# A change to a kernel

A Trainium2 kernel in raw Bass. Each change is traced through the code before it is run; then its result is given, and at the end why.

## The inputs

The reference program's inputs, by name, type and shape:

~~~text
L0_attn_x: float32 [4, 512, 128]
L0_attn_w_qkv: float32 [128, 384]
L0_attn_w_proj: float32 [128, 128]
L0_ffn_Wg: float32 [8, 128, 128]
L0_ffn_Wu: float32 [8, 128, 128]
L0_ffn_Wd: float32 [8, 128, 128]
L0_ffn_Wr: float32 [128, 8]
L0_ffn_temperature: float32 [1]
L1_attn_Wq: float32 [128, 128]
L1_attn_bq: float32 [128]
L1_attn_Wk: float32 [128, 128]
L1_attn_bk: float32 [128]
L1_attn_Wv: float32 [128, 128]
L1_attn_bv: float32 [128]
L1_attn_Wo: float32 [128, 128]
L1_attn_bo: float32 [128]
L1_ffn_router_w: float32 [32, 128]
L1_ffn_router_bias: float32 [32]
L1_ffn_gate_w: float32 [32, 128, 128]
L1_ffn_up_w: float32 [32, 128, 128]
L1_ffn_down_w: float32 [32, 128, 128]
L1_ffn_sgate_w: float32 [512, 128]
L1_ffn_sup_w: float32 [512, 128]
L1_ffn_sdown_w: float32 [128, 512]
~~~

## The kernel

This version passes the check below.

~~~python
import math
from contextlib import ExitStack, contextmanager
import numpy as np
import concourse.bass as bass
from concourse import mybir
F32 = mybir.dt.float32
F32R = mybir.dt.float32r
U32 = mybir.dt.uint32
ALU = mybir.AluOpType
ACT = mybir.ActivationFunctionType
AX = mybir.AxisListType.X
P = 128
class Track:
    def __init__(self, sem, step=1):
        self.sem, self.step = sem, step
        self.base, self.local, self.per_iter, self.i = 0, 0, None, None
    def now(self):
        if self.i is None:
            return self.sem, self.base + self.local
        return self.sem, self.i * self.per_iter + (self.base + self.local)
    def mark(self, instruction):
        instruction.then_inc(self.sem, self.step)
        self.local += self.step
        return self.now()
def need(engine, *values):
    for sem, value in values:
        if sem is not None and not (isinstance(value, int) and value <= 0):
            engine.wait_ge(sem, value)
def skew(n, *stages):
    for t in range(n + len(stages) - 1):
        for k, stage in enumerate(stages):
            if 0 <= t - k < n:
                stage(t - k)
@contextmanager
def loop(nc, count, marks):
    with nc.Fori(0, count) as i:
        for t, n in marks.items():
            t.base, t.local, t.per_iter, t.i = t.base + t.local, 0, n * t.step, i
        yield i
        wrong = {t.sem.name: t.local // t.step for t, n in marks.items() if t.local != n * t.step}
        assert not wrong, f"marks per iteration: {wrong}"
        for t in marks:
            t.base, t.local, t.i = t.base + count * t.per_iter, 0, None
def build(nc, a, out):
    B, S, D = a["x"].shape
    T = B * S
    NT = T // P
    TB = S // P
    GW = 4 * P
    NG = T // GW
    PE, DVE, SCL, POOL, SP = nc.tensor, nc.vector, nc.scalar, nc.gpsimd, nc.sync
    with ExitStack() as ctx:
        tracks = {}
        def sb(name, shape, dt=F32):
            return ctx.enter_context(nc.sbuf_tensor(name, shape, dt))
        def track(name, step=1):
            if name not in tracks:
                tracks[name] = Track(ctx.enter_context(nc.semaphore(name)), step)
            return tracks[name]
        for name in LOOP_TRACKS:
            t = track(name, 16 if "load" in name else 1)
            SP.sem_inc(t.sem, t.step)
            t.local = t.step
        nc.all_engine_barrier()
        bank = [ctx.enter_context(nc.psum_tensor(f"bank{n}", [P, 512], F32)) for n in range(8)]
        x = sb("x", [P, NT, D])
        xn = sb("xn", [P, NT, D])
        xnT = sb("xnT", [P, T])
        ident = sb("ident", [P, P])
        ident2 = sb("ident2", [P, 64])
        headmask = sb("headmask", [P, 16])
        blockones = sb("blockones", [P, P])
        iota_e = sb("iota_e", [P, 32])
        stats = sb("stats", [P, NT, 6])
        mv = sb("mv", [P, NT, 2])
        rstd = sb("rstd", [P, NT])
        s_x = track("x_loaded", 16)
        s_w = track("small_loaded", 16)
        s_c = track("const_pool")
        s_cv = track("const_dve")
        xr = a["x"].rearrange("b (t p) d -> p (b t) d", p=P)
        s_x.mark(SP.dma_start(x[:, :, :], xr))
        def load(name, shape, src):
            t = sb(name, shape)
            s_w.mark(SCL.dma_start(t[:], src))
            return t
        Wr0 = load("Wr0", [D, 8], a["Wr"])
        temp = load("temp", [P, 1], a["temp"].rearrange("(o a) -> o a", o=1).broadcast_to([P, 1]))
        wqkv = load("wqkv", [D, 3 * D], a["wqkv"])
        wproj = load("wproj", [D, D], a["wproj"])
        Wr1 = load("Wr1", [D, 32], a["WrT"])
        rbias = load("rbias", [P, 32], a["rbias"].rearrange("(o a) -> o a", o=1).broadcast_to([P, 32]))
        wq1, wk1, wv1, wo1 = (load(n, [D, D], a[n]) for n in ("Wq", "Wk", "Wv", "Wo"))
        bq1, bk1 = (load(n, [D, 1], a[n].rearrange("(d o) -> d o", o=1)) for n in ("bq", "bk"))
        bv1, bo1 = (load(n, [P, D], a[n].rearrange("(o d) -> o d", o=1).broadcast_to([P, D])) for n in ("bv", "bo"))
        s_c.mark(POOL.memset(ident[:, :], 0.0))
        s_c.mark(POOL.memset(ident2[:, :], 0.0))
        s_c.mark(POOL.memset(headmask[:, :], 1.0))
        s_c.mark(POOL.iota(iota_e[:, :], pattern=[[1, 32]], base=0, channel_multiplier=0,
                           allow_small_or_imprecise_dtypes=True))
        need(POOL, s_c.now())
        s_c.mark(POOL.affine_select(out=ident[:, :], in_=ident[:, :], compare_op=ALU.not_equal, fill=1.0,
                                    base=0, pattern=[[-1, P]], channel_multiplier=1))
        for base in (0, -64):
            s_c.mark(POOL.affine_select(out=ident2[:, :], in_=ident2[:, :], compare_op=ALU.not_equal, fill=1.0,
                                        base=base, pattern=[[-1, 64]], channel_multiplier=1))
            need(POOL, s_c.now())
        s_c.mark(POOL.affine_select(out=headmask[:, :], in_=headmask[:, :], compare_op=ALU.is_ge, fill=0.0,
                                    base=0, pattern=[[-8, 16]], channel_multiplier=1))
        need(POOL, s_c.now())
        s_c.mark(POOL.affine_select(out=headmask[:, :], in_=headmask[:, :], compare_op=ALU.is_ge, fill=0.0,
                                    base=7, pattern=[[8, 16]], channel_multiplier=-1))
        mhalf = sb("mhalf", [P, NT])
        s_c.mark(POOL.memset(mhalf[:, :], -0.5))
        s_cv.mark(DVE.memset(blockones[0:64, 0:64], 1.0))
        s_cv.mark(DVE.memset(blockones[0:64, 64:P], 0.0))
        s_cv.mark(DVE.memset(blockones[64:P, 0:64], 0.0))
        s_cv.mark(DVE.memset(blockones[64:P, 64:P], 1.0))
        need(DVE, s_w.now())
        s_cv.mark(DVE.reciprocal(temp[:, 0:1], temp[:, 0:1]))
        for e in (PE, SCL, DVE):
            need(e, s_c.now(), s_cv.now(), s_w.now(), s_x.now())
        need(POOL, s_cv.now(), s_w.now(), s_x.now())
        s_res = track("x_updated")
        s_ln = {n: track(f"ln_{n}") for n in ("stats", "pow", "norm", "transposed", "evacuated")}
        def layernorm_T(updated, then=lambda g, xT_at: None, banks=(bank[6], bank[7])):
            done, pow_at = [None] * NG, [None] * NG
            def statistics(g):
                ts = range(4 * g, 4 * g + 4)
                need(DVE, updated[g])
                for t in ts:
                    v = s_ln["stats"].mark(DVE.bn_stats(out=stats[:, t, :], in_=x[:, t, :]))
                need(DVE, v)
                for t in ts:
                    v = s_ln["stats"].mark(DVE.bn_aggr(out=mv[:, t, :], in_=stats[:, t, :]))
                need(DVE, v)
                r = rstd[:, 4 * g:4 * g + 4]
                need(POOL, s_ln["stats"].mark(DVE.tensor_scalar(r, mv[:, 4 * g:4 * g + 4, 1], 1e-5, None, ALU.add)))
                pow_at[g] = s_ln["pow"].mark(POOL.tensor_tensor(r, r, mhalf[:, 4 * g:4 * g + 4], ALU.pow))
            def normalise(g):
                need(DVE, pow_at[g])
                if g == 0:
                    need(DVE, s_ln["transposed"].now())
                for t in range(4 * g, 4 * g + 4):
                    v = s_ln["norm"].mark(DVE.tensor_scalar(xn[:, t, :], x[:, t, :], mv[:, t, 0:1], rstd[:, t:t + 1],
                                                            ALU.subtract, ALU.mult))
                b = banks[g % 2]
                need(PE, v, updated[g], done[g - 2] if g > 1 else (None, 0))
                for t in range(4 * g, 4 * g + 4):
                    last = PE.transpose(b[:, t % 4 * P:(t % 4 + 1) * P], xn[:, t, :], ident[:, :])
                need(SCL, s_ln["transposed"].mark(last))
                done[g] = s_ln["evacuated"].mark(SCL.copy(xnT[:, g * GW:(g + 1) * GW], b[:, :]))
            skew(NG, statistics, normalise, lambda g: then(g, done[g]))
            return done
        x_high, x_low = sb("x_high", [P, T], F32R), sb("x_low", [P, T], F32R)
        w_high, w_low = ([sb(f"w_{n}{p}", [P, 2, P], F32R) for p in range(2)] for n in ("high", "low"))
        s_split = track("split")
        s_high = track("x_high_made")
        def split_x(g, xT_at):
            cols = slice(g * GW, (g + 1) * GW)
            need(SCL, xT_at)
            need(POOL, s_high.mark(SCL.copy(x_high[:, cols], xnT[:, cols])))
            return s_split.mark(POOL.tensor_tensor(x_low[:, cols], xnT[:, cols], x_high[:, cols], ALU.subtract))
        wbuf = [sb(f"wbuf{p}", [P, 3, P]) for p in range(2)]
        sg = [sb(f"sg{p}", [P, GW]) for p in range(2)]
        hT = [sb(f"hT{p}", [P, GW]) for p in range(2)]
        wtab = sb("wtab", [P, NT, 32])
        NE = 4
        def expert_loop(E, weights, shared, x_at, logits_read, route, route_steps):
            ld = [track(f"expert_load{p}", 16) for p in range(2)]
            ws = [track(f"expert_split{p}") for p in range(2)]
            gate, up, down = track("expert_gate"), track("expert_up"), track("expert_down")
            silu, hid, acc = track("expert_silu"), track("expert_hidden"), s_res
            psG, psU = bank[0:2], bank[2:4]
            first_row = NE if shared else 0
            def earlier(at, n):
                return at[0], at[1] - n
            def load(row, p):
                need(SP, down.now())
                ld[p].mark(SP.dma_start(wbuf[p][:, :, :], weights[bass.ds(row, 1), :, :, :]
                                        .rearrange("o p k n -> p (o k) n")))
            def split_w(p):
                need(DVE, ld[p].now())
                need(DVE, ws[p].mark(DVE.tensor_copy(w_high[p][:, :, :], wbuf[p][:, 0:2, :])))
                ws[p].mark(DVE.tensor_tensor(w_low[p][:, :, :], wbuf[p][:, 0:2, :], w_high[p][:, :, :], ALU.subtract))
            def product3(ps, p, n, cols):
                PE.matmul(ps, w_high[p][:, n, :], x_high[:, cols], start=True, stop=False)
                PE.matmul(ps, w_high[p][:, n, :], x_low[:, cols], start=False, stop=False)
                return PE.matmul(ps, w_low[p][:, n, :], x_high[:, cols], start=False, stop=True)
            def gate_up(p, g, q, gate_free, up_free, *inputs):
                cols = slice(g * GW, (g + 1) * GW)
                need(PE, gate_free, *inputs)
                gate.mark(product3(psG[q][:, :], p, 0, cols))
                need(PE, up_free)
                up.mark(product3(psU[q][:, :], p, 1, cols))
            def block(i, shared_block=False, first=False, last=False):
                SI, HI, DN, AC = [silu.now()], [hid.now()], [down.now()], [acc.now()]
                pending, ends = None, []
                psO = bank[4:8] if shared_block else bank[4:6]
                def add(m, g, ps, d):
                    need(DVE, d)
                    xg = x[:, 4 * g:4 * g + 4, :]
                    if shared_block:
                        last_add = DVE.scalar_tensor_tensor(out=xg, in0=ps[:, :].rearrange("p (j d) -> p j d", d=D),
                                                            scalar=0.5, in1=xg, op0=ALU.mult, op1=ALU.add)
                    else:
                        for j in range(4):
                            t = 4 * g + j
                            last_add = DVE.scalar_tensor_tensor(
                                out=x[:, t, :], in0=ps[:, j * P:(j + 1) * P], scalar=wtab[:, t, bass.ds(i * NE + m, 1)],
                                in1=x[:, t, :], op0=ALU.mult, op1=ALU.add)
                    AC.append(acc.mark(last_add))
                    ends.append(AC[-1])
                if first:
                    split_w(0)
                    gate_up(0, 0, 0, (None, 0), (None, 0), x_at[0], ws[0].now())
                for s in range(4 * NE):
                    m, g = divmod(s, 4)
                    p, q = m % 2, s % 2
                    G, U = gate.now(), up.now()
                    if first:
                        for _ in range(route_steps[s]):
                            next(route, None)
                    n = s + 1
                    if not (last and n == 4 * NE):
                        inputs = [ws[n // 4 % 2].now()] if n % 4 == 0 else []
                        if first and n < 4:
                            inputs.append(x_at[n])
                        gate_up(n // 4 % 2, n % 4, n % 2, SI[-1], logits_read if first and n == 1 else HI[-1], *inputs)
                    need(SCL, G, HI[-2] if s else earlier(HI[0], 1))
                    SI.append(silu.mark(SCL.activation(sg[q][:, :], psG[q][:, :], ACT.Silu)))
                    need(DVE, SI[-1], U, DN[-2] if s else earlier(DN[0], 1))
                    HI.append(hid.mark(DVE.tensor_tensor(hT[q][:, :], sg[q][:, :], psU[q][:, :], ALU.mult)))
                    ps = psO[g] if shared_block else psO[q]
                    need(PE, HI[-1])
                    if not shared_block:
                        need(PE, AC[s - 1] if s else earlier(AC[0], 1))
                    for j in range(4):
                        flags = (dict(start=m == j == 0, stop=m == j == NE - 1, skip_group_check=True) if shared_block
                                 else dict(start=True, stop=True))
                        last_product = PE.matmul(ps[:, j * P:(j + 1) * P], hT[q][:, j * P:(j + 1) * P], wbuf[p][:, 2, :], **flags)
                    DN.append(down.mark(last_product))
                    if pending:
                        add(*pending)
                    pending = (m, g, ps, DN[-1]) if not shared_block or m == NE - 1 else None
                    if g == 2 and not (last and m == NE - 1):
                        split_w(1 - p)
                    if g == 3 and not (last and m >= NE - 2):
                        load((0 if shared_block else i * NE + first_row) + m + 2, p)
                add(*pending)
                return ends[-NG:]
            load(0, 0)
            load(1, 1)
            if shared:
                block(0, shared_block=True, first=True)
            else:
                block(0, first=True)
            for _ in route:
                pass
            done_blocks = 0 if shared else 1
            blocks = E // NE
            per_block = {gate: 16, up: 16, down: 16, silu: 16, hid: 16, acc: 16, ld[0]: 2, ld[1]: 2, ws[0]: 4, ws[1]: 4}
            if blocks - 1 > done_blocks:
                with loop(nc, blocks - 1 - done_blocks, per_block) as i:
                    block(i)
            return block(blocks - 1, last=True)
        r = {n: sb(f"r_{n}", [P, NT, 32]) for n in ("a", "b", "c", "d")}
        top = sb("top", [P, NT, 8])
        topi = sb("topi", [P, NT, 8], U32)
        topf = sb("topf", [P, NT, 8])
        red = {n: sb(f"red_{n}", [P, NT]) for n in ("a", "b", "c", "d")}
        def chained(tr, engine, instruction):
            v = tr.mark(instruction)
            need(engine, v)
            return v
        def routed_layernorm(W, E, updated):
            x_at, lg = [], []
            def group(g, xT_at):
                need(PE, xT_at, updated[-1])
                for t in range(4 * g, 4 * g + 4):
                    last = PE.matmul(bank[3][:, t * E:(t + 1) * E], xnT[:, t * P:(t + 1) * P], W[:, :], start=True, stop=True)
                lg.append(track("route_logits").mark(last))
                x_at.append(split_x(g, xT_at))
            layernorm_T(updated, group)
            return x_at, lg[-1]
        def bcast(ap2, n):
            return ap2.unsqueeze(2).broadcast_to([P, NT, n])
        ROUTE0 = [24, 100] + [0] * (4 * NE - 2)
        ROUTE1 = [3] * (4 * NE)
        def top_mask(tr, scores, E, k, mask, tmp):
            for t in range(NT):
                v = tr.mark(DVE.max(out=top[:, t, :], in_=scores[:, t, 0:E]))
                if t % 4 == 3:
                    yield
            need(DVE, v)
            for t in range(NT):
                v = tr.mark(DVE.max_index(out=topi[:, t, :], in_max=top[:, t, :], in_values=scores[:, t, 0:E]))
                if t % 4 == 3:
                    yield
            need(DVE, v)
            chained(tr, DVE, DVE.tensor_copy(topf[:, :, :], topi[:, :, :]))
            yield
            io = iota_e[:, 0:E].unsqueeze(1).broadcast_to([P, NT, E])
            for n in range(k):
                dst = mask if n == 0 else tmp
                chained(tr, DVE, DVE.tensor_tensor(dst[:, :, 0:E], io, bcast(topf[:, :, n], E), ALU.is_equal))
                yield
                if n:
                    chained(tr, DVE, DVE.tensor_tensor(mask[:, :, 0:E], mask[:, :, 0:E], tmp[:, :, 0:E], ALU.add))
                    yield
        def ffn0(updated):
            E = 8
            CENTER, LOWER, UPPER = 1.0 / math.e, 0.5 - math.log(4.0 / 3.0), 0.5
            x_at, lg = routed_layernorm(Wr0, E, updated)
            dv, ac = track("route_dve"), track("route_act")
            z, inh, w, fb = (r[n][:, :, 0:E] for n in "abcd")
            ps = bank[3][:, 0:NT * E].rearrange("p (t e) -> p t e", e=E)
            need(DVE, lg)
            c = lambda ins: chained(dv, DVE, ins)
            logits_read = dv.mark(DVE.tensor_scalar(z, ps, temp[:, 0:1], None, ALU.mult))
            need(SCL, logits_read)
            sigmoid_at = ac.mark(SCL.activation(z, z, ACT.Exp, scale=-1.0))
            def route():
                need(DVE, sigmoid_at)
                c(DVE.tensor_scalar(z, z, 1.0, None, ALU.add))
                yield
                c(DVE.reciprocal(inh, z))
                yield
                c(DVE.tensor_scalar(z, inh, CENTER, None, ALU.subtract))
                yield
                c(DVE.tensor_scalar(w, z, -1.0, None, ALU.mult))
                yield
                v = c(DVE.tensor_tensor(z, z, w, ALU.max))
                yield
                need(SCL, v)
                ac.mark(SCL.activation(w, z, ACT.Exp, scale=-10.0))
                v = ac.mark(SCL.activation(fb, z, ACT.Exp, scale=-1.0 / 0.3))
                need(DVE, v)
                c(DVE.tensor_scalar(z, inh, LOWER, None, ALU.is_ge))
                yield
                c(DVE.tensor_tensor(w, w, z, ALU.mult))
                yield
                c(DVE.tensor_scalar(z, inh, UPPER, None, ALU.is_le))
                yield
                c(DVE.tensor_tensor(w, w, z, ALU.mult))
                yield
                c(DVE.tensor_reduce(out=red["a"][:, :], in_=w, axis=AX, op=ALU.add))
                yield
                c(DVE.tensor_scalar(red["a"][:, :], red["a"][:, :], 1e-8, None, ALU.is_lt))
                yield
                c(DVE.tensor_scalar(red["b"][:, :], red["a"][:, :], -1.0, 1.0, ALU.mult, ALU.add))
                yield
                yield from top_mask(dv, r["d"], E, 2, r["a"], r["b"])
                c(DVE.tensor_tensor(fb, fb, z, ALU.mult))
                yield
                c(DVE.tensor_reduce(out=red["c"][:, :], in_=fb, axis=AX, op=ALU.add))
                yield
                c(DVE.tensor_scalar(red["c"][:, :], red["c"][:, :], 1e-8, None, ALU.max))
                yield
                c(DVE.reciprocal(red["c"][:, :], red["c"][:, :]))
                yield
                c(DVE.tensor_tensor(red["c"][:, :], red["c"][:, :], red["a"][:, :], ALU.mult))
                yield
                c(DVE.tensor_tensor(fb, fb, bcast(red["c"][:, :], E), ALU.mult))
                yield
                c(DVE.tensor_tensor(w, w, bcast(red["b"][:, :], E), ALU.mult))
                yield
                c(DVE.tensor_tensor(w, w, fb, ALU.add))
                yield
                c(DVE.tensor_reduce(out=red["c"][:, :], in_=w, axis=AX, op=ALU.add))
                yield
                c(DVE.tensor_scalar(red["c"][:, :], red["c"][:, :], 1e-8, None, ALU.max))
                yield
                c(DVE.reciprocal(red["c"][:, :], red["c"][:, :]))
                yield
                c(DVE.tensor_scalar(red["c"][:, :], red["c"][:, :], 0.5, None, ALU.mult))
                yield
                v = c(DVE.tensor_tensor(wtab[:, :, 0:E], w, bcast(red["c"][:, :], E), ALU.mult))
                yield
            return expert_loop(E, a["ffn0_w"], False, x_at, logits_read, route(), ROUTE0)
        def ffn1(updated):
            E = 32
            x_at, lg = routed_layernorm(Wr1, E, updated)
            dv, ac = track("route_dve"), track("route_act")
            z, w, sc = (r[n][:, :, :] for n in "abd")
            ps = bank[3][:, 0:NT * E].rearrange("p (t e) -> p t e", e=E)
            need(DVE, lg)
            c = lambda ins: chained(dv, DVE, ins)
            logits_read = c(DVE.tensor_tensor(z, ps, rbias[:, :].unsqueeze(1).broadcast_to([P, NT, E]), ALU.add))
            def route():
                c(DVE.tensor_reduce(out=red["a"][:, :], in_=z, axis=AX, op=ALU.max))
                yield
                v = c(DVE.tensor_tensor(z, z, bcast(red["a"][:, :], E), ALU.subtract))
                yield
                need(SCL, v)
                v = ac.mark(SCL.activation(z, z, ACT.Exp))
                need(DVE, v)
                c(DVE.tensor_reduce(out=red["a"][:, :], in_=z, axis=AX, op=ALU.add))
                yield
                c(DVE.reciprocal(red["a"][:, :], red["a"][:, :]))
                yield
                c(DVE.tensor_tensor(sc, z, bcast(red["a"][:, :], E), ALU.mult))
                yield
                yield from top_mask(dv, r["d"], E, 4, r["a"], r["b"])
                c(DVE.tensor_tensor(sc, sc, z, ALU.mult))
                yield
                c(DVE.tensor_reduce(out=red["a"][:, :], in_=sc, axis=AX, op=ALU.add))
                yield
                c(DVE.tensor_scalar(red["a"][:, :], red["a"][:, :], 1e-12, None, ALU.max))
                yield
                c(DVE.reciprocal(red["a"][:, :], red["a"][:, :]))
                yield
                c(DVE.tensor_scalar(red["a"][:, :], red["a"][:, :], 0.5, None, ALU.mult))
                yield
                c(DVE.tensor_tensor(wtab[:, :, 0:E], sc, bcast(red["a"][:, :], E), ALU.mult))
                yield
            return expert_loop(E, a["ffn1_w"], True, x_at, logits_read, route(), ROUTE1)
        H, HD, M = 16, 8, 64
        NK = H // 2
        R = S // M
        qT, kT = sb("qT", [P, T]), sb("kT", [P, T])
        v_sb = sb("v_sb", [P, NT, D])
        klm, qlm = sb("klm", [P, B, M]), sb("qlm", [P, B, M])
        QB, KB = sb("QB", [P, B, H * M]), sb("KB", [P, B, H * M])
        m1 = [sb(f"m1_{p}", [P, NK]) for p in range(2)]
        r1 = sb("r1", [P, NK, 2])
        E3, E3T = sg + [sb("E3_2", [P, GW])], hT
        m3, s3 = sb("m3", [P, B, NK]), sb("s3", [P, B, NK])
        m2, s2, rden = sb("m2", [P, NK]), sb("s2", [P, NK]), sb("rden", [P, B, NK])
        K = [sb(f"K{b}", [P, NK, M]) for b in range(B)]
        KT = sb("KT", [P, NK, M])
        E1 = [sb(f"E1_{p}", [P, H * M]) for p in range(2)]
        E1T = [sb(f"E1T_{p}", [P, NK, P]) for p in range(2)]
        TC = M + HD
        A, Q = ([sb(f"{n}{b}", [P, NK, TC]) for b in range(B)] for n in ("A", "Q"))
        y = [A[b][:, :, M:TC] for b in range(B)]
        A_part = [sb(f"A_part{b}", [P, NK, M]) for b in range(B)]
        y_part = [sb(f"y_part{b}", [P, NK, HD]) for b in range(B)]
        BD = E1T + [e[:, :].rearrange("p (k c) -> p k c", c=P) for e in E1]
        WC = 2 * HD + 2
        WB = sb("WB", [P, B, NK, WC])
        sv = [sb(f"sv{p}", [P, D]) for p in range(2)]
        svT = [sb(f"svT{p}", [P, D]) for p in range(2)]
        HALF = [slice(0, 64), slice(64, P)]
        pe, dv, ac, po = track("attn_pe"), track("attn_dve"), track("attn_act"), track("attn_pool")
        newton = [{n: track(f"newton{b}_{n}") for n in ("pe", "dve", "act")} for b in range(B)]
        def V(ins):
            return chained(dv, DVE, ins)
        def m8(ap2):
            return ap2.unsqueeze(2).broadcast_to([P, NK, M])
        def pv(b):
            return b[:, :].rearrange("p (k m) -> p k m", m=M)
        def pairs(ap2):
            return ap2.unsqueeze(1).broadcast_to([P, NK, M])
        def attn0_constants():
            chained(po, POOL, POOL.memset(WB[:, :, :, :], 0.0))
            need(POOL, po.now())
            chained(po, POOL, POOL.memset(WB[0:64, :, :, 2 * HD:2 * HD + 1], 1.0))
            v = chained(po, POOL, POOL.memset(WB[64:P, :, :, 2 * HD + 1:WC], 1.0))
            for bd in BD:
                v = chained(po, POOL, POOL.memset(bd[:, :, :], 0.0))
            for e in (DVE, SCL, PE):
                need(e, v)
        def attn0(updated):
            xT = layernorm_T(updated)
            for e in (DVE, SCL, PE, POOL):
                need(e, updated[-1])
            q_at, k_at, v_at, QB_at, KB_at, klm_at, proj = ([None] * B for _ in range(7))
            free = {}
            def project(b):
                cols = slice(b * S, (b + 1) * S)
                bq, bk, bv = bank[3 * (b % 2)], bank[3 * (b % 2) + 1], bank[3 * (b % 2) + 2]
                need(PE, xT[b], *free.get(b - 2, ()))
                pq = pe.mark(PE.matmul(bq[:, :], wqkv[:, 0:D], xnT[:, cols], start=True, stop=True))
                pk = pe.mark(PE.matmul(bk[:, :], wqkv[:, D:2 * D], xnT[:, cols], start=True, stop=True))
                for j in range(TB):
                    t = b * TB + j
                    last = PE.matmul(bv[:, j * P:(j + 1) * P], xnT[:, t * P:(t + 1) * P], wqkv[:, 2 * D:3 * D],
                                     start=True, stop=True)
                pvv = pe.mark(last)
                need(SCL, pq)
                q_at[b] = ac.mark(SCL.mul(qT[:, cols], bq[:, :], HD ** -0.5))
                need(DVE, pk)
                k_at[b] = dv.mark(DVE.tensor_copy(kT[:, cols], bk[:, :]))
                need(SCL, pvv)
                v_at[b] = ac.mark(SCL.copy(v_sb[:, b * TB:(b + 1) * TB, :], bv[:, :].rearrange("p (j d) -> p j d", d=D)))
                free[b] = (q_at[b], k_at[b], v_at[b])
            def landmarks(b):
                cols = slice(b * S, (b + 1) * S)
                need(DVE, q_at[b], k_at[b])
                for src, lm in ((qT, qlm), (kT, klm)):
                    dv.mark(DVE.tensor_reduce(out=lm[:, b, :], in_=src[:, cols].rearrange("p (m r) -> p m r", r=R), axis=AX, op=ALU.add))
                need(DVE, dv.now())
                for lm in (qlm, klm):
                    klm_at[b] = dv.mark(DVE.tensor_scalar(lm[:, b, :], lm[:, b, :], 1.0 / R, None, ALU.mult))
                need(DVE, dv.now())
                need(POOL, dv.now())
                hm = headmask[:, :].unsqueeze(2).broadcast_to([P, H, M])
                for eng, tr, lm, dst, at in ((DVE, dv, qlm, QB, QB_at), (POOL, po, klm, KB, KB_at)):
                    at[b] = chained(tr, eng, eng.tensor_tensor(dst[:, b, :].rearrange("p (h m) -> p h m", m=M),
                                                      lm[:, b, :].unsqueeze(1).broadcast_to([P, H, M]), hm, ALU.mult))
            skew(B, project, landmarks)
            Qp = lambda b, k: QB[:, b, k * 2 * M:(k + 1) * 2 * M]
            e3_at, e3T_free, s_free, t_free, sc_at, tr_at, kv_done = {}, {}, {}, {}, {}, {}, {}
            bankK, bank2 = bank[4], bank[5]
            fronts = (q_at[-1], k_at[-1], v_at[-1])
            def scores3(i):
                b, k = divmod(i, NK)
                need(PE, QB_at[b], k_at[b], s_free.get(i - 2, fronts[0]), fronts[1], fronts[2])
                sc_at[i] = pe.mark(PE.matmul(bank[i % 2][:, :], Qp(b, k), kT[:, b * S:(b + 1) * S], start=True, stop=True))
                need(DVE, sc_at[i])
                v = dv.mark(DVE.tensor_reduce(out=m3[:, b, k:k + 1], in_=bank[i % 2][:, :], axis=AX, op=ALU.max, negate=True))
                need(SCL, v, tr_at.get(i - 3, (None, 0)))
                e3_at[i] = s_free[i] = ac.mark(SCL.activation(E3[i % 3][:, :], bank[i % 2][:, :], ACT.Exp,
                                                              bias=m3[:, b, k:k + 1], accum_out=s3[:, b, k:k + 1]))
            def transpose3(i):
                b, k = divmod(i, NK)
                bt = bank[2 + i % 2]
                need(PE, e3_at[i], t_free.get(i - 2, (None, 0)))
                for j in range(TB):
                    last = PE.transpose(bt[:, j * P:(j + 1) * P], E3[i % 3][:, j * P:(j + 1) * P], ident[:, :])
                tr_at[i] = pe.mark(last)
                eng, tr = ((SCL, ac), (DVE, dv))[i % 2]
                need(eng, tr_at[i], kv_done.get(i - 2, (None, 0)))
                cp = SCL.copy(E3T[i % 2][:, :], bt[:, :]) if eng is SCL else DVE.tensor_copy(E3T[i % 2][:, :], bt[:, :])
                t_free[i] = tr.mark(cp)
            def values3(i):
                b, k = divmod(i, NK)
                need(PE, t_free[i])
                for j in range(TB):
                    last = PE.matmul(bankK[:, (b * NK + k) * 16:(b * NK + k + 1) * 16], E3T[i % 2][:, j * P:(j + 1) * P],
                                     v_sb[:, b * TB + j, k * 16:(k + 1) * 16], start=(j == 0), stop=(j == TB - 1))
                kv_done[i] = pe.mark(last)
            k2 = {}
            def kernel2(i):
                b, step = divmod(i, NK)
                kc = K[b]
                if step == 0:
                    need(PE, k2.get("A", fronts[2]), klm_at[b])
                    for k in range(NK):
                        last = PE.matmul(bank2[:, k * M:(k + 1) * M], Qp(b, k), klm[:, b, :], start=True, stop=True)
                    need(DVE, pe.mark(last))
                    V(DVE.tensor_reduce(out=m2[:, :], in_=pv(bank2), axis=AX, op=ALU.max))
                    k2["sub"] = dv.mark(DVE.tensor_tensor(kc[:, :, :], pv(bank2), m8(m2[:, :]), ALU.subtract))
                elif step == 1:
                    need(SCL, k2["sub"])
                    k2["exp"] = ac.mark(SCL.activation(kc[:, :, :], kc[:, :, :], ACT.Exp))
                elif step == 2:
                    need(DVE, k2["exp"])
                    V(DVE.tensor_reduce(out=s2[:, :], in_=kc[:, :, :], axis=AX, op=ALU.add))
                    V(DVE.reciprocal(s2[:, :], s2[:, :]))
                    k2["K"] = dv.mark(DVE.tensor_tensor(kc[:, :, :], kc[:, :, :], m8(s2[:, :]), ALU.mult))
                elif step == 4:
                    need(PE, k2["K"], k2["sub"], k2.get("KT", (None, 0)))
                    k2["sum"] = pe.mark(PE.matmul(bank2[:, :], blockones[:, :], kc[:, :, :], start=True, stop=True))
                    for k in range(NK):
                        for r in HALF:
                            last = PE.matmul(bank[6][r, k * M:(k + 1) * M], kc[r, k, :], ident2[r, :], start=True, stop=True)
                    k2["kt"] = pe.mark(last)
                    need(DVE, k2["sum"])
                    V(DVE.tensor_reduce(out=rden[:, b, :], in_=pv(bank2), axis=AX, op=ALU.max))
                    k2["rden"] = V(DVE.reciprocal(rden[:, b, :], rden[:, b, :]))
                    need(SCL, k2["kt"])
                    k2["KT"] = ac.mark(SCL.copy(KT[:, :, :], pv(bank[6])))
                elif step == 6:
                    need(PE, k2["KT"], k2["rden"])
                    for k in range(NK):
                        for r in HALF:
                            last = PE.matmul(bank2[r, k * M:(k + 1) * M], KT[r, k, :], KT[r, k, :], start=True, stop=True)
                    need(DVE, pe.mark(last))
                    k2["A"] = V(DVE.tensor_tensor(A[b][:, :, 0:M], pv(bank2), m8(rden[:, b, :]), ALU.mult))
                    need(POOL, k2["A"])
                    for h, r in enumerate(HALF):
                        k2["BD"] = po.mark(POOL.tensor_copy(BD[b][r, :, M * h:M * h + M], A[b][r, :, 0:M]))
            skew(B * NK, scores3, lambda i: None, transpose3, values3, kernel2)
            need(DVE, kv_done[B * NK - 1], ac.now())
            V(DVE.reciprocal(s3[:, :, :], s3[:, :, :]))
            kv = bankK[:, :].rearrange("p (g d) -> p g d", d=2 * HD)
            for h, r in enumerate(HALF):
                for b in range(B):
                    y_at = V(DVE.tensor_tensor(A[b][r, :, M:TC], kv[r, b * NK:(b + 1) * NK, HD * h:HD * h + HD],
                                        s3[r, b, :].unsqueeze(2).broadcast_to([64, NK, HD]), ALU.mult))
            need(PE, y_at, k2["BD"])
            need(SCL, y_at, k2["BD"])
            def mat(b, h):
                return bank[b + 4 * h][:, 0:4 * TC].rearrange("p (k c) -> p k c", c=TC)[:, :, 0:M]
            def vec(b, h):
                return bank[b + 4 * h][:, 0:4 * TC].rearrange("p (k c) -> p k c", c=TC)[:, :, M:TC]
            def square(b, X):
                for k in range(NK):
                    c = k % 4 * TC
                    last = PE.matmul(bank[b + 4 * (k // 4)][:, c:c + TC], BD[b][:, k, :], X[:, k, :], start=True, stop=True)
                return newton[b]["pe"].mark(last)
            def times_vectors(b, X):
                for k in range(NK):
                    for r in HALF:
                        c = k % 4 * TC
                        last = PE.matmul(bank[b + 4 * (k // 4)][r, c + M:c + TC], X[r, k, 0:M], X[r, k, M:TC],
                                         start=True, stop=True)
                return newton[b]["pe"].mark(last)
            def block_diagonal(b, X, at):
                need(SCL, at)
                for h, r in enumerate(HALF):
                    last = SCL.copy(BD[b][r, :, M * h:M * h + M], X[r, :, 0:M])
                newton[b]["act"].mark(last)
            def combine(out, in0, scalar, in1, op1):
                return DVE.scalar_tensor_tensor(out=out, in0=in0, scalar=scalar, in1=in1, op0=ALU.mult, op1=op1)
            def newton_step(last_step):
                for b in range(B):
                    need(PE, newton[b]["dve"].now(), newton[b]["act"].now())
                    sq = square(b, A[b])
                    if not last_step:
                        need(SCL, newton[b]["dve"].now())
                        A_part_at = newton[b]["act"].mark(SCL.mul(A_part[b][:, :, :], A[b][:, :, 0:M], 13 / 4))
                    need(DVE, sq)
                    for h in range(2):
                        ks = slice(4 * h, 4 * h + 4)
                        last = combine(Q[b][:, ks, 0:M], A[b][:, ks, 0:M], -3.5, mat(b, h), ALU.add)
                    Q_at = newton[b]["dve"].mark(last)
                    if not last_step:
                        block_diagonal(b, Q[b], Q_at)
                        need(DVE, A_part_at)
                    for h in range(2):
                        ks = slice(4 * h, 4 * h + 4)
                        combine(Q[b][:, ks, M:TC], y[b][:, ks, :], 3.5, vec(b, h), ALU.subtract)
                        last = combine(y_part[b][:, ks, :], y[b][:, ks, :], 13 / 2.75, vec(b, h), ALU.subtract)
                        if not last_step:
                            last = combine(A_part[b][:, ks, :], mat(b, h), -2.75 / 4, A_part[b][:, ks, :], ALU.add)
                    newton[b]["dve"].mark(last)
                for b in range(B):
                    need(PE, newton[b]["dve"].now(), newton[b]["act"].now())
                    need(DVE, times_vectors(b, Q[b]) if last_step else square(b, Q[b]))
                    if not last_step:
                        for h in range(2):
                            ks = slice(4 * h, 4 * h + 4)
                            last = combine(A[b][:, ks, 0:M], mat(b, h), -0.25, A_part[b][:, ks, :], ALU.add)
                        block_diagonal(b, A[b], newton[b]["dve"].mark(last))
                    for h in range(2):
                        ks = slice(4 * h, 4 * h + 4)
                        last = combine(y[b][:, ks, :], y_part[b][:, ks, :], 2.75, vec(b, h), ALU.add)
                    need(DVE, newton[b]["dve"].mark(last))
            for n in range(6):
                newton_step(n == 5)
            for b in range(B):
                need(PE, newton[b]["dve"].now())
                for k in range(NK):
                    for r in HALF:
                        last = PE.matmul(bank[b][r, k * HD:(k + 1) * HD], K[b][r, k, :], A[b][r, k, M:TC], start=True, stop=True)
                need(DVE, pe.mark(last))
                for h, r in enumerate(HALF):
                    WB_at = dv.mark(DVE.scalar_tensor_tensor(
                        out=WB[r, b, :, HD * h:HD * h + HD], in0=bank[b][r, 0:NK * HD].rearrange("p (k d) -> p k d", d=HD),
                        scalar=0.25 ** 6, in1=rden[r, b, :].unsqueeze(2).broadcast_to([64, NK, HD]), op0=ALU.mult, op1=ALU.mult))
            need(PE, dv.now(), *(n["dve"].now() for n in newton))
            e1_at, h_free, c_done, t1_free, sv_done, sv_free, svT_done, svT_ev, pr_done = ({} for _ in range(9))
            def scores1(t):
                b, j = divmod(t, TB)
                need(PE, KB_at[b], q_at[b])
                for h in range(2):
                    i = 2 * t + h
                    need(PE, h_free.get(i - 3, (None, 0)))
                    at = pe.mark(PE.matmul(bank[i % 3][:, :], qT[:, t * P:(t + 1) * P], KB[:, b, h * 512:(h + 1) * 512], start=True, stop=True))
                    need(DVE, at, c_done.get(t - 2, (None, 0)))
                    V(DVE.tensor_reduce(out=m1[h][:, :], in_=pv(bank[i % 3]), axis=AX, op=ALU.max))
                    h_free[i] = dv.mark(DVE.tensor_tensor(E1[t % 2][:, h * 512:(h + 1) * 512].rearrange("p (k m) -> p k m", m=M),
                                                          pv(bank[i % 3]), m8(m1[h][:, :]), ALU.subtract))
                    need(SCL, h_free[i])
                    e1_at[t] = ac.mark(SCL.activation(E1[t % 2][:, h * 512:(h + 1) * 512], E1[t % 2][:, h * 512:(h + 1) * 512], ACT.Exp))
            def transpose1(t):
                need(PE, e1_at[t])
                for h in range(2):
                    need(PE, t1_free.get((t - 1, h), (None, 0)))
                    for k in range(4):
                        last = PE.transpose(bank[3 + h][:, k * P:(k + 1) * P], E1[t % 2][:, (4 * h + k) * P:(4 * h + k + 1) * P], ident[:, :])
                    c_done[t] = pe.mark(last)
                    need(SCL, c_done[t], sv_done.get(t - 2, (None, 0)))
                    t1_free[t, h] = ac.mark(SCL.copy(E1T[t % 2][:, 4 * h:4 * h + 4, :], bank[3 + h][:, :].rearrange("p (k t) -> p k t", t=P)))
            def values1(t):
                b = t // TB
                need(PE, t1_free[t, 1], sv_free.get(t - 1, (None, 0)))
                for k in range(NK):
                    last = PE.matmul(bank[5][:, k * WC:(k + 1) * WC], E1T[t % 2][:, k, :], WB[:, b, k, :], start=True, stop=True)
                sv_done[t] = pe.mark(last)
                o = bank[5][:, 0:NK * WC].rearrange("p (k c) -> p k c", c=WC)
                need(DVE, sv_done[t], svT_done.get(t - 2, (None, 0)))
                V(DVE.reciprocal(r1[:, :, :], o[:, :, 2 * HD:WC]))
                sv_free[t] = dv.mark(DVE.tensor_tensor(sv[t % 2][:, :].rearrange("p (k h d) -> p k h d", h=2, d=HD),
                                                       o[:, :, 0:2 * HD].rearrange("p k (h d) -> p k h d", d=HD),
                                                       r1[:, :, :].unsqueeze(3).broadcast_to([P, NK, 2, HD]), ALU.mult))
            def transpose_sv(t):
                need(PE, sv_free[t], svT_ev.get(t - 1, (None, 0)))
                svT_done[t] = pe.mark(PE.transpose(bank[6][:, 0:P], sv[t % 2][:, :], ident[:, :]))
                need(SCL, svT_done[t], pr_done.get(t - 2, (None, 0)))
                svT_ev[t] = ac.mark(SCL.copy(svT[t % 2][:, :], bank[6][:, 0:P]))
            res = {}
            def output(t):
                need(PE, svT_ev[t], res.get(t - 1, (None, 0)))
                pr_done[t] = pe.mark(PE.matmul(bank[7][:, 0:D], svT[t % 2][:, :], wproj[:, :], start=True, stop=True))
                need(DVE, pr_done[t])
                res[t] = s_res.mark(DVE.tensor_tensor(x[:, t, :], bank[7][:, 0:D], x[:, t, :], ALU.add))
            skew(NT, scores1, transpose1, values1, transpose_sv, output)
            return [res[TB * b + TB - 1] for b in range(B)]
        NW = 2 * S // P - 1
        Ew = [sb(f"Ew{p}", [P, P]) for p in range(3)]
        EwT = [sb(f"EwT{p}", [P, P]) for p in range(2)]
        mw, sw = sb("mw", [P, B * NW]), sb("sw", [P, B * NW])
        bqs = sb("bqs", [P, 1])
        oT = [sb(f"oT{p}", [P, S]) for p in range(2)]
        ORDER = [w for w in range(0, NW, 2)] + [w for w in range(1, NW, 2)]
        def attn1(updated):
            SC = 1.0 / math.sqrt(8.0)
            xT = layernorm_T(updated)
            for e in (DVE, SCL, PE, POOL):
                need(e, updated[-1])
            vw = QB
            V(DVE.tensor_scalar(bqs[:, :], bq1[:, :], SC, None, ALU.mult))
            need(SCL, dv.now())
            q_at, k_at, v_at = ([None] * B for _ in range(3))
            def project(b):
                cols = slice(b * S, (b + 1) * S)
                need(PE, xT[b])
                if b:
                    need(PE, q_at[b - 1], k_at[b - 1])
                pq = pe.mark(PE.matmul(bank[0][:, :], wq1[:, :], xnT[:, cols], start=True, stop=True))
                pk = pe.mark(PE.matmul(bank[1][:, :], wk1[:, :], xnT[:, cols], start=True, stop=True))
                need(SCL, pq)
                q_at[b] = ac.mark(SCL.activation(qT[:, cols], bank[0][:, :], ACT.Identity, bias=bqs[:, 0:1], scale=SC))
                need(SCL, pk)
                k_at[b] = ac.mark(SCL.activation(kT[:, cols], bank[1][:, :], ACT.Identity, bias=bk1[:, 0:1]))
                for g, n in ((0, 4), (1, NW - 4)):
                    bk = bank[2 + 2 * (b % 2) + g]
                    if b > 1:
                        need(PE, v_at[b - 2])
                    for w in range(n):
                        c = b * S + (4 * g + w) * 64
                        last = PE.matmul(bk[:, w * P:(w + 1) * P], xnT[:, c:c + P], wv1[:, :], start=True, stop=True)
                    need(DVE, pe.mark(last))
                    v_at[b] = dv.mark(DVE.tensor_tensor(vw[:, b, 4 * g * D:(4 * g + n) * D].rearrange("p (w d) -> p w d", d=D),
                                                        bk[:, 0:n * P].rearrange("p (w d) -> p w d", d=D),
                                                        bv1[:, :].unsqueeze(1).broadcast_to([P, n, D]), ALU.add))
            for b in range(B):
                project(b)
            need(PE, dv.now(), ac.now())
            s_at, n_at, t_at, c_at, o_at, res = ({} for _ in range(6))
            def scores(i):
                b, n = divmod(i, NW)
                w = ORDER[n]
                win = slice(b * S + w * 64, b * S + w * 64 + P)
                bs, e = bank[i % 2], Ew[i % 3]
                need(PE, s_at.get(i - 2, (None, 0)))
                need(DVE, pe.mark(PE.matmul(bs[:, 0:P], qT[:, win], kT[:, win], start=True, stop=True)))
                v = dv.mark(DVE.tensor_reduce(out=mw[:, i:i + 1], in_=bs[:, 0:P], axis=AX, op=ALU.max, negate=True))
                need(SCL, v, t_at.get(i - 3, (None, 0)))
                s_at[i] = ac.mark(SCL.activation(e[:, :], bs[:, 0:P], ACT.Exp, bias=mw[:, i:i + 1], accum_out=sw[:, i:i + 1]))
            def normalise(i):
                e = Ew[i % 3]
                need(DVE, s_at[i])
                V(DVE.reciprocal(sw[:, i:i + 1], sw[:, i:i + 1]))
                n_at[i] = dv.mark(DVE.tensor_scalar(e[:, :], e[:, :], sw[:, i:i + 1], None, ALU.mult))
            def transposed(i):
                need(PE, n_at[i], c_at.get(i - 2, (None, 0)))
                t_at[i] = pe.mark(PE.transpose(bank[2 + i % 2][:, 0:P], Ew[i % 3][:, :], ident[:, :]))
                need(SCL, t_at[i], o_at.get(i - 2, (None, 0)))
                c_at[i] = ac.mark(SCL.copy(EwT[i % 2][:, :], bank[2 + i % 2][:, 0:P]))
            ev = {}
            def values(i):
                b, n = divmod(i, NW)
                w = ORDER[n]
                bo = bank[4 + b % 2]
                need(PE, c_at[i], ev.get(b - 2, (None, 0)))
                o_at[i] = pe.mark(PE.matmul(bo[:, w * 64:w * 64 + P], vw[:, b, w * D:(w + 1) * D], EwT[i % 2][:, :],
                                            start=(n == 0), stop=(n == NW - 1), skip_group_check=True))
                if n == NW - 1:
                    need(SCL, o_at[i], res.get(b - 2, (None, 0)))
                    o = oT[b % 2]
                    SCL.copy(o[:, 0:64], bo[:, 0:64])
                    SCL.mul(o[:, 64:S - 64], bo[:, 64:S - 64], 0.5)
                    ev[b] = ac.mark(SCL.copy(o[:, S - 64:S], bo[:, S - 64:S]))
            def output(i):
                b, n = divmod(i, NW)
                if n != NW - 1:
                    return
                bo = bank[6 + b % 2]
                need(PE, ev[b], res.get(b - 2, (None, 0)))
                for j in range(TB):
                    last = PE.matmul(bo[:, j * P:(j + 1) * P], oT[b % 2][:, j * P:(j + 1) * P], wo1[:, :], start=True, stop=True)
                need(DVE, pe.mark(last))
                xs = x[:, b * TB:(b + 1) * TB, :]
                V(DVE.tensor_tensor(xs, bo[:, :].rearrange("p (j d) -> p j d", d=D), xs, ALU.add))
                res[b] = s_res.mark(DVE.tensor_tensor(xs, xs, bo1[:, :].unsqueeze(1).broadcast_to([P, TB, D]), ALU.add))
            skew(B * NW, scores, normalise, transposed, values, output)
            return [res[b] for b in range(B)]
        attn0_constants()
        up = [s_x.now()] * NG
        up = ffn0(up)
        up = attn0(up)
        up = ffn0(up)
        up = ffn1(up)
        up = attn1(up)
        up = ffn1(up)
        s_out = track("stored", 16)
        need(SP, s_res.now())
        s_out.mark(SP.dma_start(out.rearrange("b (t p) d -> p (b t) d", p=P), x[:, :, :]))
        need(SP, s_out.now())
LOOP_TRACKS = ("expert_load0 expert_load1 expert_gate expert_up expert_down expert_split0 expert_split1 expert_silu expert_hidden "
               "x_updated").split()
_X = "x wqkv wproj Wr temp WrT rbias Wq Wk Wv Wo bq bk bv bo ffn0_w ffn1_w".split()
def kernel(**inputs):
    import numpy as _np
    import concourse.bacc as _bacc
    from concourse import mybir as _mybir
    from concourse.bass_utils import run_bass_kernel_spmd as _run
    i = {k: _np.asarray(v) for k, v in inputs.items()}
    t = lambda w: w.transpose(0, 2, 1)
    rows = lambda w: w.reshape(4, P, w.shape[1])
    g0, u0, d0 = (i[f"L0_ffn_{n}"] for n in ("Wg", "Wu", "Wd"))
    g1 = _np.concatenate([t(rows(i["L1_ffn_sgate_w"])), t(i["L1_ffn_gate_w"])])
    u1 = _np.concatenate([t(rows(i["L1_ffn_sup_w"])), t(i["L1_ffn_up_w"])])
    d1 = _np.concatenate([i["L1_ffn_sdown_w"].T.reshape(4, P, P), t(i["L1_ffn_down_w"])])
    a = {
        "x": i["L0_attn_x"], "wqkv": i["L0_attn_w_qkv"], "wproj": i["L0_attn_w_proj"],
        "Wr": i["L0_ffn_Wr"], "temp": i["L0_ffn_temperature"],
        "WrT": i["L1_ffn_router_w"].T, "rbias": i["L1_ffn_router_bias"],
        "Wq": i["L1_attn_Wq"], "Wk": i["L1_attn_Wk"], "Wv": i["L1_attn_Wv"], "Wo": i["L1_attn_Wo"],
        "bq": i["L1_attn_bq"], "bk": i["L1_attn_bk"], "bv": i["L1_attn_bv"], "bo": i["L1_attn_bo"],
        "ffn0_w": _np.stack([g0, u0, d0], axis=2),
        "ffn1_w": _np.stack([g1, u1, d1], axis=2),
    }
    nc = _bacc.Bacc("TRN2", target_bir_lowering=False, num_devices=1)
    arrays, aps = {}, {}
    for name in _X:
        v = _np.ascontiguousarray(a[name])
        arrays[f"in_{name}"] = v
        aps[name] = nc.dram_tensor(f"in_{name}", v.shape, _mybir.dt.from_np(v.dtype), kind="ExternalInput").ap()
    out = nc.dram_tensor("out", a["x"].shape, _mybir.dt.float32, kind="ExternalOutput").ap()
    build(nc, aps, out)
    return _run(nc, [arrays], core_ids=[0]).results[0]["out"]
~~~

## The check

Each version is built for the chip and then run in the instruction-level simulator with its race detector on. The run must end, and the outputs must be finite and agree with the reference within bounds. A version can fail by a data race, a semaphore race, a deadlock, NaN or inf, wrong values, a read of memory that it has not written, or a refusal by the build. The simulator fills memory that was never written with NaN and refuses most reads of bytes that still belong to an earlier tile.

## Change 1, to the kernel above

~~~diff
--- before.py
+++ after.py
@@ -501,8 +501,9 @@
                                                       lm[:, b, :].unsqueeze(1).broadcast_to([P, H, M]), hm, ALU.mult))
             skew(B, project, landmarks)
             Qp = lambda b, k: QB[:, b, k * 2 * M:(k + 1) * 2 * M]
+            y_at = {}
             e3_at, e3T_free, s_free, t_free, sc_at, tr_at, kv_done = {}, {}, {}, {}, {}, {}, {}
-            bankK, bank2 = bank[4], bank[5]
+            bankK, bank2 = (bank[4], bank[7]), bank[5]
             fronts = (q_at[-1], k_at[-1], v_at[-1])
             def scores3(i):
                 b, k = divmod(i, NK)
@@ -526,9 +527,9 @@
                 t_free[i] = tr.mark(cp)
             def values3(i):
                 b, k = divmod(i, NK)
-                need(PE, t_free[i])
+                need(PE, t_free[i], y_at.get(b - 2, (None, 0)))
                 for j in range(TB):
-                    last = PE.matmul(bankK[:, (b * NK + k) * 16:(b * NK + k + 1) * 16], E3T[i % 2][:, j * P:(j + 1) * P],
+                    last = PE.matmul(bankK[b % 2][:, (b * NK + k) * 16:(b * NK + k + 1) * 16], E3T[i % 2][:, j * P:(j + 1) * P],
                                      v_sb[:, b * TB + j, k * 16:(k + 1) * 16], start=(j == 0), stop=(j == TB - 1))
                 kv_done[i] = pe.mark(last)
             k2 = {}
@@ -572,16 +573,19 @@
                     need(POOL, k2["A"])
                     for h, r in enumerate(HALF):
                         k2["BD"] = po.mark(POOL.tensor_copy(BD[b][r, :, M * h:M * h + M], A[b][r, :, 0:M]))
-            skew(B * NK, scores3, lambda i: None, transpose3, values3, kernel2)
-            need(DVE, kv_done[B * NK - 1], ac.now())
-            V(DVE.reciprocal(s3[:, :, :], s3[:, :, :]))
-            kv = bankK[:, :].rearrange("p (g d) -> p g d", d=2 * HD)
-            for h, r in enumerate(HALF):
-                for b in range(B):
-                    y_at = V(DVE.tensor_tensor(A[b][r, :, M:TC], kv[r, b * NK:(b + 1) * NK, HD * h:HD * h + HD],
-                                        s3[r, b, :].unsqueeze(2).broadcast_to([64, NK, HD]), ALU.mult))
-            need(PE, y_at, k2["BD"])
-            need(SCL, y_at, k2["BD"])
+            def normalise3(i):
+                b, k = divmod(i, NK)
+                if k != NK - 1:
+                    return
+                need(DVE, kv_done[i], e3_at[i])
+                V(DVE.reciprocal(s3[:, b, :], s3[:, b, :]))
+                kv = bankK[b % 2][:, :].rearrange("p (g d) -> p g d", d=2 * HD)
+                for h, r in enumerate(HALF):
+                    y_at[b] = dv.mark(DVE.tensor_tensor(A[b][r, :, M:TC], kv[r, b * NK:(b + 1) * NK, HD * h:HD * h + HD],
+                                                        s3[r, b, :].unsqueeze(2).broadcast_to([64, NK, HD]), ALU.mult))
+            skew(B * NK, scores3, kernel2, transpose3, values3, normalise3)
+            need(SCL, y_at[B - 1], k2["BD"])
+            need(DVE, y_at[B - 1])
             def mat(b, h):
                 return bank[b + 4 * h][:, 0:4 * TC].rearrange("p (k c) -> p k c", c=TC)[:, :, 0:M]
             def vec(b, h):
@@ -605,9 +609,11 @@
                 newton[b]["act"].mark(last)
             def combine(out, in0, scalar, in1, op1):
                 return DVE.scalar_tensor_tensor(out=out, in0=in0, scalar=scalar, in1=in1, op0=ALU.mult, op1=op1)
-            def newton_step(last_step):
+            def newton_step(first_step, last_step):
                 for b in range(B):
                     need(PE, newton[b]["dve"].now(), newton[b]["act"].now())
+                    if first_step:
+                        need(PE, y_at[b], k2["BD"])
                     sq = square(b, A[b])
                     if not last_step:
                         need(SCL, newton[b]["dve"].now())
@@ -640,7 +646,7 @@
                         last = combine(y[b][:, ks, :], y_part[b][:, ks, :], 2.75, vec(b, h), ALU.add)
                     need(DVE, newton[b]["dve"].mark(last))
             for n in range(6):
-                newton_step(n == 5)
+                newton_step(n == 0, n == 5)
             for b in range(B):
                 need(PE, newton[b]["dve"].now())
                 for k in range(NK):
@@ -790,9 +796,9 @@
                 res[b] = s_res.mark(DVE.tensor_tensor(xs, xs, bo1[:, :].unsqueeze(1).broadcast_to([P, TB, D]), ALU.add))
             skew(B * NW, scores, normalise, transposed, values, output)
             return [res[b] for b in range(B)]
-        attn0_constants()
         up = [s_x.now()] * NG
         up = ffn0(up)
+        attn0_constants()
         up = attn0(up)
         up = ffn0(up)
         up = ffn1(up)
~~~

### Trace

1. The hunks, in order.
 - `y_at = {}` becomes a dict, and `bankK` becomes the pair `(bank[4], bank[7])`. `bank2` stays `bank[5]`.
 - `values3` writes `bankK[b % 2]` and adds a PE wait on `y_at[b - 2]`.
 - The block after the skew becomes stage `normalise3`, once per batch. It touches `s3`, `A[b][:, :, M:TC]`, banks 4 and 7, and semaphore `attn_dve`. `kernel2` moves from offset 4 to offset 1. Waits remain for SCL and one is added for DVE; the PE wait goes.
 - `newton_step` gains `first_step`, with PE waits on `y_at[b]` and `k2["BD"]`.
 - `attn0_constants()` runs after the first `ffn0`; it touches `WB` and `BD` (`E1T`, `E1`).

2. Sizes. `matmul(bank[i % 2][:, :], Qp(b, k), kT[:, b * S:(b + 1) * S]` fills 512 columns, so S=512 and TB=4. The four entries of `BD` and the four values of g in `block` give B=NG=4. NK=8, so the skew runs 32 items. At trip t the order is scores3(t), kernel2(t-1), transpose3(t-2), values3(t-3), normalise3(t-4).

3. Bank 7 before its new use. Who touched it last? `layernorm_T` transposes odd groups into it and SCL evacuates it as `done[3]`. `project(3)` has `need(PE, xT[b])`, which is `done[3]`, so PE has met that evacuation before values3(8). Bank 4 held `bk` of `project(3)`; `scores3` waits for `fronts[1]`, which is `k_at[3]`. Both banks are free.

4. Reuse of a K bank. Batch 0 uses bank 4 for i=0..7, and normalise3(7) reads it at t=11. At t=11 values3(8) writes bank 7, so PE and DVE are on different banks. Batch 2 starts with values3(16) at t=19; `y_at[0]` was set at t=11, so `.get` returns a real value rather than `(None, 0)`. Batch 3 starts at t=27 and `y_at[1]` was set at t=19. Each `y_at[b]` is the second of two marks on `attn_dve`, so reaching it counts both half reads. The bank × quadrant collision rule is met.

5. Accumulation bits. Each 16-column group runs j=0..3 back to back, with `start=(j == 0)`. A start clears bits over the whole bank, as the Trainium skill's PSUM page says, but not data, and the earlier groups in that bank are finished. The index `(b * NK + k) * 16` reaches 512 at most, and `kv[r, b * NK:(b + 1) * NK, ...]` reads the same columns in the same bank.

6. `normalise3` inputs. `need(DVE, kv_done[i], e3_at[i])` with k=7: PE marks count all eight products of that batch, and `e3_at[i]` counts the SCL exponentials whose `accum_out` fills `s3[:, b, 0:8]`. SCL may be writing `s3[:, b + 1, ...]` meanwhile, which is other bytes. `V(DVE.reciprocal(...))` waits on its own semaphore before the multiply reads `s3`. The multiply has one PSUM input and one SBUF input and writes SBUF, which is legal on DVE; all start at partition 0 or at 64 together.

7. `kernel2` at offset 1. Is `Qp(b, k)` ready for PE at step 0? kernel2(8b) runs at t=8b+1, while scores3(8b) already made PE wait on `QB_at[b]`; `klm_at[b]` is waited on directly. Bank 5 is covered by `fronts[2]` for b=0 and by `k2["A"]` afterwards. Steps 1, 2, 4 and 6 carry their own waits: `k2["sub"]`, `k2["exp"]`, `k2["K"]`, `k2["KT"]`, `k2["rden"]`. Bank 6 was last evacuated as `done[2]`, which `project(2)` waited for. No step borrowed an order from values3 before it.

8. The other stages keep their offsets. `E3[i % 3]` waits `tr_at[i - 3]`, recorded at t=i-1. `E3T[i % 2]`, written at t=i+2, waits `kv_done[i - 2]`, recorded at t=i+1. Could the interleaving deadlock? Every `need` takes a mark already placed in trace order, so no cycle is possible, and each of pe, dv, ac and po is incremented by one engine only.

9. Newton's first PE writes. The old `need(PE, y_at, k2["BD"])` covered all batches at once; is the per-batch form enough? square(0) writes banks 0 and 4, waiting only `y_at[0]` and `k2["BD"]`. Bank 4 was last read by normalise3(23), at t=27, for batch 2. `k2["BD"]` of batch 3 is made in kernel2(30) at t=31, after `need(POOL, k2["A"])`. That `k2["A"]` is a later `attn_dve` count than `y_at[2]`, so waiting BD implies `y_at[2]`. This transitive chain closes the suspicion.

10. The remaining Newton banks. Banks 0 and 1: transpose3(30) and (31) made PE wait on `e3_at`, and each exponential followed the DVE maximum. Banks 2 and 3: values3(30) and (31) waited `t_free`. Bank 5: its last reader is `k2["A"]` of batch 3, under `k2["BD"]`. Bank 6: PE waited `k2["KT"]` in step 6. Bank 7: square(3) waits `y_at[3]`, whose count also covers `y_at[1]`. While DVE still reads bank 7 for batch 3, PE writes only banks 0, 4, 1, 5, 2 and 6.

11. Newton's operands. square(b) reads all 72 columns of `A[b]`: columns 0:64 come from `k2["A"]`, ordered through BD, and 64:72 from `y_at[b]`. `BD[b]` is covered by the last `attn_pool` mark, which counts all four batches. SCL reads `A[b]` in `SCL.mul` after `need(SCL, y_at[B - 1], k2["BD"])`. DVE reads `A` and `y` after `need(DVE, y_at[B - 1])`, which settles the same-engine read-after-write that the DVE page warns about. The dropped DVE wait on `ac.now()` was needed only for `s3`, now under `e3_at`; `A_part` keeps `A_part_at`.

12. Moved constants. Does anything use `WB`, `E1` or `E1T` before attn0? The first `ffn0` names none of them. The memsets chain on `attn_pool`, and DVE, SCL and PE wait on the last before attn0 begins. POOL's later `tensor_copy` into `BD` follows chained memsets. The semaphore is not among the expert loop's marks, so its counts stay plain integers.

13. Later reuse. `scores1` writes `E1`, the memory of `BD[2]` and `BD[3]`, after a PE product that follows every Newton square on the in-order PE. The last SCL block-diagonal writes were waited for by PE through `newton[b]["act"]`. Names hold too: `y_at` is assigned once in `attn0`, and the two-argument `newton_step` call matches.

14. Weighing: no fault found. The riskiest new access is square(0) overwriting bank 4 without a direct wait on `y_at[2]`; `need(PE, y_at[b], k2["BD"])` closes it, since batch 3's BD follows a later DVE count. The arithmetic is unchanged. The forecast is that it passes.

Verdict before the run: it passes the check (chance of passing: 93 in 100).

### Result

The version passed the check.

## Why change 1 passed

A near version failed with a data race:

~~~text
PsumBankConflict: PSUM bank conflict (core 0): DVE READ(bank4) and the earlier PE WRITE(bank4) both use PSUM bank 4, partitions 0-31, and nothing orders them: the earlier instruction is PE instruction #538 and engine DVE is only synchronized with PE instructions through #525.
Prior Instruction I-1891 :  PE Matmult out=[dt.float32@bank4_set+144:[[512, 128], [1, 16]]] in=[dt.float32@v_sb_set+912:[[2048, 128], [1, 16]], dt.float32@hT1_set+384:[[512, 128], [1, 128]]] start_tensor_calc=False stop_tensor_calc=True tile_size=(128, 128) tile_position=(0, 0)  update:S[attn_pe]++1
[cut]
~~~

From that version to this one (the hunks that bear on the fault; 3 others are left out):

~~~diff
--- before.py
+++ after.py
@@ -502,6 +502,7 @@
             skew(B, project, landmarks)
             Qp = lambda b, k: QB[:, b, k * 2 * M:(k + 1) * 2 * M]
+            y_at = {}
             e3_at, e3T_free, s_free, t_free, sc_at, tr_at, kv_done = {}, {}, {}, {}, {}, {}, {}
-            bankK, bank2 = bank[4], bank[5]
+            bankK, bank2 = (bank[4], bank[7]), bank[5]
             fronts = (q_at[-1], k_at[-1], v_at[-1])
             def scores3(i):
@@ -527,7 +528,7 @@
             def values3(i):
                 b, k = divmod(i, NK)
-                need(PE, t_free[i])
+                need(PE, t_free[i], y_at.get(b - 2, (None, 0)))
                 for j in range(TB):
-                    last = PE.matmul(bankK[:, (b * NK + k) * 16:(b * NK + k + 1) * 16], E3T[i % 2][:, j * P:(j + 1) * P],
+                    last = PE.matmul(bankK[b % 2][:, (b * NK + k) * 16:(b * NK + k + 1) * 16], E3T[i % 2][:, j * P:(j + 1) * P],
                                      v_sb[:, b * TB + j, k * 16:(k + 1) * 16], start=(j == 0), stop=(j == TB - 1))
                 kv_done[i] = pe.mark(last)
@@ -573,5 +574,4 @@
                     for h, r in enumerate(HALF):
                         k2["BD"] = po.mark(POOL.tensor_copy(BD[b][r, :, M * h:M * h + M], A[b][r, :, 0:M]))
-            y_at, kv = {}, bankK[:, :].rearrange("p (g d) -> p g d", d=2 * HD)
             def normalise3(i):
                 b, k = divmod(i, NK)
@@ -580,4 +580,5 @@
                 need(DVE, kv_done[i], e3_at[i])
                 V(DVE.reciprocal(s3[:, b, :], s3[:, b, :]))
+                kv = bankK[b % 2][:, :].rearrange("p (g d) -> p g d", d=2 * HD)
                 for h, r in enumerate(HALF):
                     y_at[b] = dv.mark(DVE.tensor_tensor(A[b][r, :, M:TC], kv[r, b * NK:(b + 1) * NK, HD * h:HD * h + HD],
~~~

The most breakable place is bank 4 between `values3` and `normalise3`. PE keeps issuing the next batch's value products while DVE still has to read the finished batch. Now `bankK[b % 2]` puts batch 1 in bank 7, and `y_at.get(b - 2, (None, 0))` holds batch 2 until batch 0 has been read.

The near version had one `bankK`, and `values3` waited only on `t_free[i]`. Its message prints a PE write at `bank4_set+144` with `v_sb_set+912`. Since 144 = 9·16 and 912 = 7·128 + 16, this is the j=3 product of `values3(9)`, batch 1. The DVE read is not printed in full, but the counts point to `normalise3(7)`. PE #538 lies 13 after #525: four products of `values3(8)`, one of `scores3(12)`, four transposes and four products of `values3(9)`. So #525 is the last transpose of `transpose3(9)`, the last PE result DVE waits for before `normalise3(7)`.

The PSUM page gives the rule: two different engines may not use one bank × quadrant at the same time, even at different columns. The message applies it as a missing order.

On a chip. No chip run of this version is shown, and a pass in the simulator leaves that open.

The trace in hindsight. Step 4 decided it: batch 1 goes to bank 7 while batch 0 is read, and `values3(16)` waits on `y_at[0]`, set at trip 11. The near run confirms the hazard that step 4 guards against. The pass fits steps 9 and 10, where `k2["BD"]` of batch 3 implies `y_at[2]`, and step 12, on the moved constants. Step 14 ranked the bank 4 overwrite in `square(0)` as riskiest; the near run broke earlier, at the `values3` and `normalise3` pair already closed in step 4.

To carry over. When a PSUM read that followed a whole loop is moved inside it, check that the producer's next writes go to another bank or wait for the read, and that a return to the first bank waits for the read. Disjoint columns of one bank do not suffice.
